# A change to a kernel

A Trainium2 kernel in raw Bass. Each change is traced through the code before it is run; then its result is given, and at the end why.

## The inputs

From the reference program:

~~~python
kernel_name = 'mk_gnn_resnorm_d2_gnn_r8_3d297f'
~~~

The reference program's inputs, by name, type and shape:

~~~text
x: float32 [6250, 256]
src: int32 [100000]
dst: int32 [100000]
L0_gnn_Wq: float32 [256, 256]
L0_gnn_Wk: float32 [256, 256]
L0_gnn_Wv: float32 [256, 256]
L0_gnn_ln_g: float32 [256]
L0_gnn_ln_b: float32 [256]
L0_gnn_W1: float32 [256, 1024]
L0_gnn_b1: float32 [1024]
L0_gnn_prelu_alpha: float32 [1024]
L0_gnn_W2: float32 [1024, 256]
L0_gnn_b2: float32 [256]
L1_gnn_W: float32 [256, 256]
L1_gnn_b: float32 [256]
~~~

## The kernel

This version passes the check below. Parts that the changes do not touch are left out, as marked.

~~~python
from contextlib import ExitStack
import concourse.bass as bass
from concourse import mybir
ALU = mybir.AluOpType
ACT = mybir.ActivationFunctionType
AX = mybir.AxisListType
F32 = mybir.dt.float32
BF16 = mybir.dt.bfloat16
I32 = mybir.dt.int32
P = 128
N_NODES, F, HEADS = 6250, 256, 8
DH = F // HEADS
N_EDGES = 100000
HID = 4 * F
HC = HID // P
FC = F // P
BIG = 1.0e30
EPS = 1e-5
WINS = -(-N_NODES // P)
WINS_PAD = WINS + 1
NODES_PAD = WINS_PAD * P
NO_NODE = WINS * P
TILES = -(-N_EDGES // P)
TROWS = 112
TPR = -(-TILES // TROWS)
TILES_PAD = TROWS * TPR
GS = 4
RING = 4
LAP = GS * RING
assert LAP * HEADS == P
SLOTS = -(-(TILES + WINS - 1) // (2 * LAP)) * 2 * LAP
SLOTS_TAB = -(-SLOTS // P) * P
SC = SLOTS_TAB // P
LAPS = SLOTS // LAP
AW = F + HEADS + 1
RW = F + AW
ENDS = 2 * LAP + 1
assert SLOTS % (2 * LAP) == 0 and SLOTS_TAB >= SLOTS + LAP and TILES_PAD >= TILES
def wait(eng, sem, value):
    if not isinstance(value, int) or value > 0:
        eng.wait_ge(sem, value)
def laps(eng, body, count):
    body(0, False)
    with eng.Fori(1, count - 1) as i:
        body(i, False)
    body(count - 1, True)
class Shared:
    def __init__(self, nc, life):
        self.nc, self.life = nc, life
    def sb(self, name, shape, dt, life):
        return life.enter_context(self.nc.sbuf_tensor(name, shape, dt))
    def ps(self, name, shape, dt, life):
        return life.enter_context(self.nc.psum_tensor(name, shape, dt))
    def sem(self, name):
        return self.life.enter_context(self.nc.semaphore(name))
def build(nc, x, xT, edges, wqkv, ln_g, ln_b, w1, b1, alpha, w2, b2, wT, bl, out):
    with ExitStack() as top:
# ... lines 58 to 60 left out
        e.kv_rows = nc.dram_tensor("kv_rows", (NODES_PAD, 2 * F), F32).ap()
        e.x1_rows = nc.dram_tensor("x1_rows", (WINS * P, F), F32).ap()
        e.cut_rows = nc.dram_tensor("cut_rows", (SLOTS_TAB, P + 1), F32).ap()
        e.src_idx = e.sb("src_idx", [P, SLOTS_TAB], I32, top)
        e.neg_loc = e.sb("neg_loc", [P, SLOTS_TAB], F32, top)
        e.win_at = e.sb("win_at", [P, SLOTS_TAB], I32, top)
        e.iota_f = e.sb("iota_f", [P, P], F32, top)
        e.ident_f = e.sb("ident_f", [P, P], F32, top)
        e.ident_b = e.sb("ident_b", [P, P], BF16, top)
        e.eps_col = e.sb("eps_col", [P, 1], F32, top)
        e.stage = e.sb("stage", [P, 2, RING, GS], I32, top)
# ... lines 72 to 87 left out
def build_tables(nc, e):
    with ExitStack() as ctx:
# ... lines 90 to 130 left out
        def _(sp):
            sp.dma_start(ed[:], e.edges.rearrange("(p t) c -> p t c", p=TROWS)).then_inc(ed_in, 16)
            sp.wait_ge(tab_d, 23)
            sp.dma_start(e.cut_rows.rearrange("(c p) r -> p c r", p=P), cut[:]).then_inc(cut_out, 16)
            sp.wait_ge(cut_out, 16)
        @block.gpsimd
        def _(pool):
# ... lines 138 to 145 left out
            pool.iota(e.iota_f[:], [[1, P]], base=0, channel_multiplier=0,
                      allow_small_or_imprecise_dtypes=True).then_inc(consts, 1)
            pool.memset(e.ident_f[:], 0.0).then_inc(consts, 1)
            pool.memset(e.head_eq[:], 1.0).then_inc(consts, 1)
            pool.memset(e.eps_col[:], EPS).then_inc(consts, 1)
# ... lines 151 to 160 left out
            pool.affine_select(e.head_eq[:].rearrange("p (h s) -> p h s", s=LAP),
                               e.head_eq[:].rearrange("p (h s) -> p h s", s=LAP),
                               [[LAP, HEADS], [0, LAP]], ALU.is_ge, 0.0, base=LAP - 1,
                               channel_multiplier=-1).then_inc(consts, 1)
            pool.wait_ge(tab_d, 14)
# ... lines 166 to 170 left out
        def _(dve):
            done = [0]
            def step(ins):
                done[0] += 1
                ins.then_inc(tab_d, 1)
                dve.wait_ge(tab_d, done[0])
# ... lines 177 to 207 left out
            step(dve.tensor_scalar(cut[:, :, 1:P], cut[:, :, 1:P], -BIG, None, ALU.mult))
            step(dve.tensor_tensor(end_diag[:], e.ident_f[:].unsqueeze(1).unsqueeze(1).to_broadcast([P, 2, SC, P]),
                                   key[:, :, P - 1::1 - P].rearrange("p c e -> p e c").unsqueeze(3).to_broadcast(
                                       [P, 2, SC, P]), ALU.mult))
            dve.wait_ge(tab_pe, 4)
            half = SLOTS_TAB // 2
            for n in range(2):
                cols = slice(n * half, (n + 1) * half)
                step(dve.tensor_copy(e.win_at[:, cols], ps_row[:, n, 0:half]))
            for c in range(SC):
                dve.wait_ge(tab_pe, 5 + c)
                step(dve.tensor_copy(e.src_idx[:, c * P:(c + 1) * P], ps_t[:, c % 4, 0, :]))
                step(dve.tensor_scalar(e.neg_loc[:, c * P:(c + 1) * P], ps_t[:, c % 4, 1, :], -1.0, None, ALU.mult))
            step(dve.tensor_copy(e.ident_b[:], e.ident_f[:]))
            step(dve.tensor_reduce(e.slot_sel[:], e.ident_f[:].rearrange("p (h s) -> p s h", s=LAP),
                                   AX.X, ALU.add))
            dve.wait_ge(tab_pe, 5 + SC)
# ... lines 225 to 244 left out
            step(dve.tensor_scalar(e.apart[:], e.apart[:], -BIG, None, ALU.mult))
            step(dve.tensor_scalar(first_win[:], e.win_at[:, 0:SLOTS:LAP], -float(P), -1.0, ALU.mult, ALU.add))
            step(dve.tensor_tensor(e.first_loc[:], end_key[:, 1, 0:SLOTS:LAP], first_win[:], ALU.add))
        @block.tensor
        def _(pe):
# ... lines 250 to 271 left out
            for c in range(SC):
                if c >= 4:
                    pe.wait_ge(tab_d, 26 + 2 * (c - 3))
                pe.transpose(ps_t[:, c % 4, 0, :], src_f[:, c, :], e.ident_f[:])
                pe.transpose(ps_t[:, c % 4, 1, :], loc_f[:, c, :], e.ident_f[:]).then_inc(tab_pe, 1)
            pe.wait_ge(tab_d, 26 + 2 * SC)
            flat = end_diag[:].rearrange("p e c n -> p (e c n)")
# ... lines 279 to 282 left out
QB = 5
QLAPS = WINS_PAD // (2 * QB)
Q_SCALE = float(F) ** -0.5
def project(nc, e):
    assert WINS_PAD % (2 * QB) == 0 and Q_SCALE == 2.0 ** -4
    with ExitStack() as ctx:
        xt = e.sb("xt", [P, 2, FC, QB * P], F32, ctx)
# ... lines 290 to 303 left out
        def _(sp):
            def load(i, b):
                wait(sp, projected, (2 * i + b - 1) * QB)
                sp.dma_start(xt[:, b], xT_v[:, :, bass.ds((2 * i + b) * (QB * P), QB * P)]).then_inc(xt_in[b], 16)
            def store(i, b):
                sp.wait_ge(kv_copied, (2 * i + b + 1) * QB)
                sp.dma_start(kv_v[:, bass.ds((2 * i + b) * QB, QB), :], kv_sb[:, b]).then_inc(kv_stored[b], 16)
            def lap(i, last):
                for b in range(2):
                    store(i, b)
                    if not last:
                        load(i + 1, b)
# ... lines 316 to 341 left out
        def _(act):
            def lap(i, last):
                for b in range(2):
                    wait(act, kv_stored[b], 16 * i)
                    for m in range(QB):
                        done = (2 * i + b) * QB + m
                        par = (b * QB + m) % 2
                        act.wait_ge(projected, done + 1)
                        act.activation(kv_sb[:, b, m, :], ps_kv[:, par, :], ACT.Copy).then_inc(kv_copied, 1)
            laps(act, lap, QLAPS)
        @block.vector
        def _(dve):
            def lap(i, last):
                for t in range(2 * QB):
                    done = 2 * QB * i + t
                    dve.wait_ge(projected, done + 1)
                    dve.tensor_scalar(e.q_all[:, bass.ds(done * F, F)], ps_q[:, t % 2, 0:F], Q_SCALE, None,
                                      ALU.mult).then_inc(q_kept, 1)
            laps(dve, lap, QLAPS)
def edge_laps(eng, turn):
    turn(0, 0, 2)
    turn(0, 1, 2)
    with eng.Fori(1, LAPS // 2 - 1) as i:
        turn(i, 0, 2)
        turn(i, 1, 2)
    turn(LAPS // 2 - 1, 0, 1)
    turn(LAPS // 2 - 1, 1, 0)
def following(i, par, by):
    return (i + (par + by) // 2, (par + by) % 2)
def edge_attention(nc, e):
    with ExitStack() as ctx:
        kv = e.sb("kv", [P, 2, RING, GS, RW], F32, ctx)
        hot_s = e.sb("hot_s", [P, 2, GS, P], BF16, ctx)
        hot_t = e.sb("hot_t", [P, 2, GS, P], F32, ctx)
        hot_m = e.sb("hot_m", [P, 2, GS, P], F32, ctx)
        score = e.sb("score", [P, HEADS, LAP], F32, ctx)
        below = e.sb("below", [P, HEADS, LAP], F32, ctx)
        cut = e.sb("cut_in", [P, 2, P + 1], F32, ctx)
        run = e.sb("run", [P, P], F32, ctx)
        run_b = e.sb("run_b", [P, P], F32, ctx)
        top_m = e.sb("top_m", [P, P], F32, ctx)
        spread = e.sb("spread", [P, ENDS], F32, ctx)
        cand = e.sb("cand", [P, 2, ENDS], F32, ctx)
        end_max = e.sb("end_max", [P, 2], F32, ctx)
        drop = e.sb("drop", [P, 2], F32, ctx)
        node_hot = e.sb("node_hot", [P, P], F32, ctx)
        head_drop = e.sb("head_drop", [P, HEADS], F32, ctx)
        rescale = e.sb("rescale", [P, HEADS], F32, ctx)
        ps_hot = e.ps("ps_hot", [P, 2, GS, P], BF16, ctx)
        ps_lap = e.ps("ps_lap", [P, 512], F32, ctx)
        ps_q = e.ps("ps_q2", [P, 2, 2, F], F32, ctx)
        ps_sum = e.ps("ps_sum", [P, GS, 512], F32, ctx)
        turned_score = ps_lap[:, 0:P]
        turned_m = ps_lap[:, P:2 * P]
        all_ends = ps_lap[:, 2 * P:2 * P + ENDS]
        node_drop = ps_lap[:, 3 * P:3 * P + HEADS]
        staged = e.sem("staged")
        rows_in = [[e.sem(f"rows_in{b}{g}") for g in range(RING)] for b in range(2)]
        pool_turns = e.sem("pool_turns")
        act_turns = e.sem("act_turns")
        cut_in = [e.sem("cut_in0"), e.sem("cut_in1")]
        cleared = e.sem("cleared")
        s_far = e.sem("s_far")
        hot_s_made = e.sem("hot_s_made")
        hot_turned = e.sem("hot_turned")
        hot_t_copied = e.sem("hot_t_copied")
        q_picked = e.sem("q_picked")
        multiplied = e.sem("multiplied")
        scored = e.sem("scored")
        score_turned = e.sem("score_turned")
        spread_made = e.sem("spread_made")
        ends_spread = e.sem("ends_spread")
# ... lines 414 to 417 left out
        m_turned = e.sem("m_turned")
        below_made = e.sem("below_made")
        exps_put = e.sem("exps_put")
        drop_rows_made = e.sem("drop_rows_made")
# ... lines 422 to 428 left out
        block = ctx.enter_context(nc.Block())
        def group_no(i, par, g):
            return (2 * i + par) * RING + g
        @block.sync
        def _(sp):
            def turn(i, par, left):
                wait(sp, m_made, 2 * i + par - 1)
                for h in range(HEADS):
                    sp.dma_start(cut[h * LAP:(h + 1) * LAP, par, :],
                                 e.cut_rows[bass.ds((2 * i + par) * LAP, LAP), :]).then_inc(cut_in[par], 16)
            edge_laps(sp, turn)
        @block.gpsimd
        def _(pool):
            def turn(i, par, left):
                for g in range(RING):
                    n = group_no(i, par, g)
                    pool.wait_ge(staged, n + 1)
                    wait(pool, summed, GS * (n - 2 * RING + 1))
                    pool.sem_inc(pool_turns, 1)
                    for j in range(GS):
                        pool.indirect_dma_start(out=kv[:, par, g, j, 0:2 * F], out_offset=None, in_=e.kv_rows[:, :],
                                                in_offset=bass.IndirectOffsetOnAxis(ap=e.stage[:, par, g, j:j + 1],
                                                                                    axis=0)
                                                ).then_inc(rows_in[par][g], 16)
            edge_laps(pool, turn)
        @block.scalar
        def _(act):
            def stage_lap(i, par):
                for g in range(RING):
                    wait(act, rows_in[par][g], 16 * GS * i)
                    act.sem_inc(act_turns, 1)
                    act.activation(e.stage[:, par, g, :], e.src_idx[:, bass.ds(group_no(i, par, g) * GS, GS)],
                                   ACT.Copy).then_inc(staged, 1)
            def make_hot(i, par, g, hot, far, made, free_sem, free_value):
                n = group_no(i, par, g)
                wait(act, free_sem, free_value)
                act.sem_inc(act_turns, 1)
                for j in range(GS):
                    ins = act.activation(hot[:, g % 2, j, :], e.iota_f[:], ACT.Abs,
                                         bias=e.neg_loc[:, bass.ds(n * GS + j, 1)])
                ins.then_inc(far, 1)
                act.wait_ge(far, n + 1)
                act.activation(hot[:, g % 2], hot[:, g % 2], ACT.Relu, bias=1.0, scale=-1.0).then_inc(made, 1)
            def hot_for_score(i, par, g):
                make_hot(i, par, g, hot_s, s_far, hot_s_made, hot_turned, group_no(i, par, g) - 1)
            def hot_for_sum(i, par, g):
                make_hot(i, par, g, hot_m, m_far, hot_m_made, summed, GS * (group_no(i, par, g) - 1))
            def copy_turned(i, par, g):
                n = group_no(i, par, g)
                act.wait_ge(hot_turned, n + 1)
                wait(act, q_picked, 2 * (n - 1))
                act.activation(hot_t[:, g % 2], ps_hot[:, g % 2], ACT.Copy).then_inc(hot_t_copied, 1)
            def exps(i, par):
                lap = 2 * i + par
                act.wait_ge(dropped, lap + 1)
                act.activation(drop[:, 1:2], drop[:, 0:1], ACT.Exp).then_inc(drop_exp, 1)
                act.wait_ge(below_made, lap + 1)
                act.activation(kv[:, par].rearrange("p g j w -> p (g j) w")[:, :, 2 * F:2 * F + HEADS],
                               below[:].rearrange("p h s -> p s h"), ACT.Exp).then_inc(exps_put, 1)
            def prepare(i, par, g):
                hot_for_score(i, par, g)
                copy_turned(i, par, g)
            def turn(i, par, left):
                for g in range(RING):
                    hot_for_sum(i, par, g)
                    if g < RING - 1:
                        if left:
                            prepare(*following(i, par, 1), g + 1)
                    elif left > 1:
                        prepare(*following(i, par, 2), 0)
                if left > 1:
                    stage_lap(*following(i, par, 2))
                if left:
                    exps(*following(i, par, 1))
            stage_lap(0, 0)
            stage_lap(0, 1)
            for g in range(RING):
                prepare(0, 0, g)
            prepare(0, 1, 0)
            act.wait_ge(cleared, 3)
            exps(0, 0)
            edge_laps(act, turn)
        @block.vector
        def _(dve):
            regs = [dve.alloc_register(f"sum_win{j}") for j in range(GS)]
            lap_reg = dve.alloc_register("lap_win")
            LAP_STEPS = 6
            def score_group(i, par, g):
                n = group_no(i, par, g)
                dve.wait_ge(rows_in[par][g], 16 * GS * (i + 1))
                for half in range(2):
                    dve.wait_ge(q_picked, 2 * n + half + 1)
                    rows = kv[:, par, g, 2 * half:2 * half + 2, 0:F]
                    dve.tensor_tensor(rows, rows, ps_q[:, half], ALU.mult).then_inc(multiplied, 1)
                if g == 0:
                    wait(dve, below_made, 2 * i + par)
                dve.wait_ge(multiplied, 2 * n + 2)
                dve.tensor_reduce(score[:, :, g * GS:(g + 1) * GS].rearrange("p h j -> p j h"),
                                  kv[:, par, g, :, 0:F].rearrange("p j (h d) -> p j h d", d=DH),
                                  AX.X, ALU.add).then_inc(scored, 1)
            def weigh_group(i, par, g):
                if g == 0:
                    dve.wait_ge(exps_put, 2 * i + par + 1)
                rows = kv[:, par, g, :, F:2 * F].rearrange("p j (h d) -> p j h d", d=DH)
                dve.tensor_tensor(rows, rows,
                                  kv[:, par, g, :, 2 * F:2 * F + HEADS].unsqueeze(3).to_broadcast([P, GS, HEADS, DH]),
                                  ALU.mult).then_inc(weighed, 1)
            def add_slots(i, par, g, slots):
                n = group_no(i, par, g)
                for j in slots:
                    if j == 0:
                        dve.reg_load(regs, e.win_at[0:1, bass.ds(n * GS, GS)])
                    win = dve.snap(regs[j], min_val=0, max_val=WINS_PAD - 1)
                    dve.wait_ge(summed, GS * n + j + 1)
                    wait(dve, added, GS * n + j)
                    dst = e.acc[:, bass.ds(win * AW, AW)]
                    dve.tensor_tensor(dst, dst, ps_sum[:, j, 0:AW], ALU.add).then_inc(added, 1)
            def own_ends(i, par):
                lap = 2 * i + par
                dve.wait_ge(cut_in[par], 16 * HEADS * (i + 1))
                dve.wait_ge(score_turned, lap + 1)
                dve.tensor_tensor_scan(run[:], cut[:, par, 0:P], turned_score, -BIG, ALU.add,
                                       ALU.max).then_inc(lap_d, 1)
                dve.tensor_tensor_scan(run_b[:, ::-1], cut[:, par, P:0:-1], turned_score[:, ::-1], -BIG, ALU.add,
                                       ALU.max).then_inc(lap_d, 1)
                dve.wait_ge(lap_d, LAP_STEPS * lap + 2)
                dve.tensor_scalar(spread[:, 0:LAP], e.slot_sel[:], run[:, P - 1:P], None,
                                  ALU.mult).then_inc(lap_d, 1)
                dve.tensor_scalar(spread[:, LAP:2 * LAP], e.slot_sel[:], run_b[:, 0:1], None,
                                  ALU.mult).then_inc(spread_made, 1)
            def maxima(i, par):
                lap = 2 * i + par
                dve.wait_ge(ends_spread, lap + 1)
                dve.tensor_tensor(cand[:], e.apart[:, bass.ds(lap, 1)].rearrange("p l a b -> p (l a) b"),
                                  all_ends.unsqueeze(1).to_broadcast([P, 2, ENDS]), ALU.add).then_inc(lap_d, 1)
                dve.wait_ge(lap_d, LAP_STEPS * lap + 4)
                dve.tensor_reduce(end_max[:], cand[:], AX.X, ALU.max).then_inc(lap_d, 1)
                dve.wait_ge(lap_d, LAP_STEPS * lap + 5)
                dve.tensor_tensor_scan(run[:], cut[:, par, 0:P], turned_score, end_max[:, 0:1], ALU.add,
                                       ALU.max).then_inc(lap_d, 1)
                dve.scalar_tensor_tensor(drop[:, 0:1], all_ends[:, ENDS - 1:ENDS], end_max[:, 0:1],
                                         e.goes_on[:, bass.ds(lap, 1)], ALU.subtract, ALU.mult).then_inc(dropped, 1)
                dve.wait_ge(lap_d, LAP_STEPS * lap + 6)
                dve.tensor_tensor_scan(top_m[:, ::-1], cut[:, par, P:0:-1], run[:, ::-1], end_max[:, 1:2], ALU.add,
                                       ALU.max).then_inc(m_made, 1)
                dve.wait_ge(m_made, lap + 1)
                dve.tensor_tensor(spread[:, ENDS - 1:ENDS], top_m[:, P - 1:P], e.slot_sel[:, LAP - 1:LAP],
                                  ALU.mult).then_inc(rescale_d, 1)
            def take_maxima(i, par):
                lap = 2 * i + par
                dve.wait_ge(m_turned, lap + 1)
                dve.tensor_tensor(below[:].rearrange("p h s -> p (h s)"), score[:].rearrange("p h s -> p (h s)"),
                                  turned_m, ALU.subtract).then_inc(below_made, 1)
                dve.tensor_scalar(node_hot[:], e.iota_f[:], e.first_loc[:, bass.ds(lap, 1)], None,
                                  ALU.is_equal).then_inc(rescale_d, 1)
                dve.wait_ge(drop_exp, lap + 1)
                own = e.ident_f[:, 0:P:LAP]
                dve.scalar_tensor_tensor(head_drop[:], own, drop[:, 1:2], own, ALU.mult,
                                         ALU.subtract).then_inc(drop_rows_made, 1)
            RESCALE_STEPS = 5
            def bring_down(i, par):
                lap = 2 * i + par
                dve.wait_ge(node_dropped, lap + 1)
                dve.reg_load(lap_reg, e.win_at[0:1, bass.ds(lap * LAP, 1)])
                win = dve.snap(lap_reg, min_val=0, max_val=WINS_PAD - 1)
                dve.tensor_scalar(rescale[:], node_drop, 1.0, None, ALU.add).then_inc(rescale_d, 1)
                dve.wait_ge(rescale_d, RESCALE_STEPS * lap + 3)
                wait(dve, added, LAP * lap)
                sums = e.acc[:, bass.ds(win * AW, F)].rearrange("p (h d) -> p h d", d=DH)
                dve.tensor_tensor(sums, sums, rescale[:].unsqueeze(2).to_broadcast([P, HEADS, DH]),
                                  ALU.mult).then_inc(rescale_d, 1)
                exps = e.acc[:, bass.ds(win * AW + F, HEADS)]
                dve.tensor_tensor(exps, exps, rescale[:], ALU.mult).then_inc(rescale_d, 1)
                dve.wait_ge(rescale_d, RESCALE_STEPS * lap + 5)
            def turn(i, par, left):
                nxt = following(i, par, 1)
                bring_down(i, par)
                for g in range(RING):
                    if left:
                        score_group(*nxt, g)
                    weigh_group(i, par, g)
                    if g > 0:
                        add_slots(i, par, g - 1, range(GS))
                if left:
                    own_ends(*nxt)
                add_slots(i, par, RING - 1, range(0, 2))
                if left:
                    maxima(*nxt)
                add_slots(i, par, RING - 1, range(2, GS))
                if left:
                    take_maxima(*nxt)
            dve.memset(e.acc[:], 0.0).then_inc(cleared, 1)
            dve.memset(kv[:, :, :, :, RW - 1:RW], 1.0).then_inc(cleared, 1)
            dve.memset(spread[:], 0.0).then_inc(cleared, 1)
            dve.wait_ge(cleared, 3)
            for g in range(RING):
                score_group(0, 0, g)
            own_ends(0, 0)
            maxima(0, 0)
            take_maxima(0, 0)
            edge_laps(dve, turn)
        @block.tensor
        def _(pe):
            regs = [pe.alloc_register(f"pick_win{j}") for j in range(GS)]
            def turn_hot(i, par, g):
                n = group_no(i, par, g)
                pe.wait_ge(hot_s_made, n + 1)
                wait(pe, hot_t_copied, n - 1)
                for j in range(GS):
                    mm = pe.transpose(ps_hot[:, g % 2, j, :], hot_s[:, g % 2, j, :], e.ident_b[:])
                mm.then_inc(hot_turned, 1)
            def pick_q(i, par, g):
                n = group_no(i, par, g)
                pe.reg_load(regs, e.win_at[0:1, bass.ds(n * GS, GS)])
                pe.wait_ge(hot_t_copied, n + 1)
                for half in range(2):
                    wait(pe, multiplied, 2 * n + half - 1)
                    for j in range(2 * half, 2 * half + 2):
                        win = pe.snap(regs[j], min_val=0, max_val=WINS_PAD - 1)
                        mm = pe.matmul(ps_q[:, half, j % 2, :], hot_t[:, g % 2, j, :],
                                       e.q_all[:, bass.ds(win * F, F)], start=True, stop=True)
                    mm.then_inc(q_picked, 1)
            def sum_group(i, par, g):
                n = group_no(i, par, g)
                pe.wait_ge(hot_m_made, n + 1)
                pe.wait_ge(weighed, n + 1)
                for j in range(GS):
                    wait(pe, added, GS * (n - 1) + j + 1)
                    pe.matmul(ps_sum[:, j, 0:AW], hot_m[:, g % 2, j, :], kv[:, par, g, j, F:RW],
                              start=True, stop=True).then_inc(summed, 1)
            def turn_score(i, par):
                lap = 2 * i + par
                pe.wait_ge(scored, RING * (lap + 1))
                wait(pe, below_made, lap)
                pe.transpose(turned_score, score[:].rearrange("p h s -> p (h s)"), e.ident_f[:]).then_inc(score_turned, 1)
            def spread_ends(i, par):
                pe.wait_ge(spread_made, 2 * i + par + 1)
                pe.matmul(all_ends, e.head_eq[:], spread[:], start=True, stop=True).then_inc(ends_spread, 1)
            def turn_m(i, par):
                lap = 2 * i + par
                pe.wait_ge(m_made, lap + 1)
                pe.transpose(turned_m, top_m[:], e.ident_f[:]).then_inc(m_turned, 1)
            def drop_nodes(i, par):
                pe.wait_ge(drop_rows_made, 2 * i + par + 1)
                pe.matmul(node_drop, node_hot[:], head_drop[:], start=True, stop=True).then_inc(node_dropped, 1)
            def turn(i, par, left):
                nxt = following(i, par, 1)
                for g in range(RING):
                    if left:
                        if g < RING - 1:
                            turn_hot(*nxt, g + 1)
                        if g > 0:
                            pick_q(*nxt, g)
                    sum_group(i, par, g)
                if left:
                    turn_score(*nxt)
                    if left > 1:
                        turn_hot(*following(i, par, 2), 0)
                    spread_ends(*nxt)
                    if left > 1:
                        pick_q(*following(i, par, 2), 0)
                    turn_m(*nxt)
                    drop_nodes(*nxt)
            pe.wait_ge(cleared, 3)
            turn_hot(0, 0, 0)
            for g in range(RING):
                if g < RING - 1:
                    turn_hot(0, 0, g + 1)
                pick_q(0, 0, g)
            turn_score(0, 0)
            turn_hot(0, 1, 0)
            spread_ends(0, 0)
            pick_q(0, 1, 0)
            turn_m(0, 0)
            drop_nodes(0, 0)
            edge_laps(pe, turn)
def edge_mean(nc, e):
    with ExitStack() as ctx:
        r_buf = e.sb("r_buf", [P, RING, GS, F], F32, ctx)
        hot = e.sb("hot", [P, 2, GS, P], F32, ctx)
        ps_sum = e.ps("ps_mean", [P, 2, GS, 512], F32, ctx)
        staged = e.sem("r_staged")
        rows_in = [e.sem(f"r_rows_in{g}") for g in range(RING)]
        pool_turns = e.sem("r_pool_turns")
        act_turns = e.sem("r_act_turns")
        cleared = e.sem("r_cleared")
        far = e.sem("r_far")
# ... lines 716 to 720 left out
        def _(pool):
            def lap(i, last):
                for g in range(RING):
                    n = i * RING + g
                    pool.wait_ge(staged, n + 1)
                    wait(pool, summed, GS * (n - RING + 1))
                    pool.sem_inc(pool_turns, 1)
                    for j in range(GS):
                        pool.indirect_dma_start(out=r_buf[:, g, j, :], out_offset=None, in_=e.x1_rows[:, :],
                                                in_offset=bass.IndirectOffsetOnAxis(ap=e.stage[:, 0, g, j:j + 1],
                                                                                    axis=0)
                                                ).then_inc(rows_in[g], 16)
            laps(pool, lap, LAPS)
        @block.scalar
        def _(act):
            def stage_group(i, g):
                act.activation(e.stage[:, 0, g, :], e.src_idx[:, bass.ds(i * LAP + g * GS, GS)],
                               ACT.Copy).then_inc(staged, 1)
            def lap(i, last):
                for g in range(RING):
                    n = i * RING + g
                    wait(act, summed, GS * (n - 1))
                    act.sem_inc(act_turns, 1)
                    for j in range(GS):
                        ins = act.activation(hot[:, g % 2, j, :], e.iota_f[:], ACT.Abs,
                                             bias=e.neg_loc[:, bass.ds(n * GS + j, 1)])
                    ins.then_inc(far, 1)
                    act.wait_ge(far, n + 1)
                    act.activation(hot[:, g % 2], hot[:, g % 2], ACT.Relu, bias=1.0, scale=-1.0).then_inc(hot_made, 1)
                    if g == 0:
                        wait(act, rows_in[RING - 1], 16 * GS * i)
                        act.sem_inc(act_turns, 1)
                        stage_group(i, RING - 1)
                    elif not last:
                        act.wait_ge(rows_in[g - 1], 16 * GS * (i + 1))
                        act.sem_inc(act_turns, 1)
                        stage_group(i + 1, g - 1)
            for g in range(RING - 1):
# ... lines 759 to 761 left out
        def _(dve):
            regs = [dve.alloc_register(f"mean_win{j}") for j in range(GS)]
            def lap(i, last):
                for g in range(RING):
                    n = i * RING + g
                    dve.reg_load(regs, e.win_at[0:1, bass.ds(n * GS, GS)])
                    for j in range(GS):
                        win = dve.snap(regs[j], min_val=0, max_val=WINS_PAD - 1)
                        dve.wait_ge(summed, GS * n + j + 1)
                        wait(dve, added, GS * n + j)
                        dst = e.acc[:, bass.ds(win * AW, F)]
                        dve.tensor_tensor(dst, dst, ps_sum[:, g % 2, j, 0:F], ALU.add).then_inc(added, 1)
            dve.memset(e.acc[:], 0.0).then_inc(cleared, 1)
# ... lines 775 to 777 left out
        def _(pe):
            def lap(i, last):
                for g in range(RING):
                    n = i * RING + g
                    pe.wait_ge(rows_in[g], 16 * GS * (i + 1))
                    pe.wait_ge(hot_made, n + 1)
                    wait(pe, added, GS * (n - 1))
                    for j in range(GS):
                        pe.matmul(ps_sum[:, g % 2, j, 0:F], hot[:, g % 2, j, :], r_buf[:, g, j, :],
                                  start=True, stop=True).then_inc(summed, 1)
            laps(pe, lap, LAPS)
PAIRS = -(-WINS // 2)
NLAPS = (PAIRS - 1) // 2
assert 2 * NLAPS == PAIRS - 1 and WINS % 2 == 1
def pair_laps(eng, body):
    body(0, 0, 2, 2, 2)
    body(1, 1, 2, 2, 2)
    with eng.Fori(1, NLAPS - 1) as i:
        body(2 * i, 0, 2, 2, 2)
        body(2 * i + 1, 1, 2, 2, 2)
    body(PAIRS - 3, 0, 2, 2, 1)
    body(PAIRS - 2, 1, 2, 1, 0)
    body(PAIRS - 1, 0, 1, 0, 0)
LN_STEPS = 7
def layer_norm(dve, step, dst, src, mv, stats, nw, settled, var_ready, std_ready, count):
    for w in range(nw):
        step(dve.bn_stats(stats[:, w, :], src[:, w, :]), w == nw - 1)
    dve.sem_inc(settled, 1)
    for w in range(nw):
        step(dve.bn_aggr(mv[:, w, 0:2], stats[:, w, :]), w == nw - 1)
    dve.sem_inc(var_ready, 1)
    dve.wait_ge(std_ready, count)
    step(dve.reciprocal(mv[:, 0:nw, 3:4], mv[:, 0:nw, 2:3]))
    for w in range(nw):
        step(dve.tensor_scalar(dst[:, w, :], src[:, w, :], mv[:, w, 0:1], mv[:, w, 3:4],
                               ALU.subtract, ALU.mult), w == nw - 1)
def root(act, mv, nw, eps_col, var_ready, std_ready, count):
    act.wait_ge(var_ready, count)
    act.activation(mv[:, 0:nw, 2:3], mv[:, 0:nw, 1:2], ACT.Sqrt, bias=eps_col).then_inc(std_ready, 1)
def node_ffn(nc, e):
    with ExitStack() as ctx:
# ... lines 819 to 828 left out
        hid = e.sb("hid", [P, HC, 2 * P], F32, ctx)
        zr = e.sb("zr", [P, 2, HEADS], F32, ctx)
        t0 = e.sb("t0", [P, 2, F], F32, ctx)
        mv = e.sb("mv", [P, 2, 4], F32, ctx)
# ... lines 833 to 858 left out
        def _(sp):
            sp.dma_start(w1_sb[:], e.w1.rearrange("(c p) n -> p c n", p=P)).then_inc(par_in, 16)
            sp.dma_start(w2_sb[:], e.w2.rearrange("(c p) n -> p c n", p=P)).then_inc(par_in, 16)
            for k, col in enumerate((e.b1, e.alpha)):
                sp.dma_start(cols[:, k, :], col).then_inc(par_in, 16)
            for k, row in enumerate((e.ln_g, e.ln_b, e.b2)):
                sp.dma_start(rows[:, k, :], row.to_broadcast([P, F])).then_inc(par_in, 16)
            def body(n, par, nw, nxt, nxt2):
                wait(sp, x1_made, n - 1)
                sp.dma_start(x_in[:, par, 0:nw, :], x_v[:, bass.ds(2 * n, nw), :]).then_inc(x_ld[par], 16)
            pair_laps(sp, body)
        @block.gpsimd
        def _(pool):
            def body(n, par, nw, nxt, nxt2):
                pool.wait_ge(x1_made, n + 1)
                pool.dma_start(x1_v[:, bass.ds(2 * n, nw), :], x1_s[:, bass.ds(2 * n, nw), :]).then_inc(x1_out, 16)
            pair_laps(pool, body)
            pool.wait_ge(x1_out, 16 * PAIRS)
        @block.vector
        def _(dve):
            done = [0]
            def pre(n, par, nw, step):
                root_no = 3 * n - 1 if not isinstance(n, int) or n > 0 else 1
                a = e.acc[:, bass.ds(2 * n * AW, nw * AW)].rearrange("p (w a) -> p w a", a=AW)
                h = t0[:, 0:nw]
                step(dve.tensor_scalar(zr[:, 0:nw], a[:, :, F:F + HEADS], 0.5, None, ALU.max))
                step(dve.reciprocal(zr[:, 0:nw], zr[:, 0:nw]))
                step(dve.tensor_tensor(h.rearrange("p w (h d) -> p w h d", d=DH),
                                       a[:, :, 0:F].rearrange("p w (h d) -> p w h d", d=DH),
                                       zr[:, 0:nw].unsqueeze(3).to_broadcast([P, nw, HEADS, DH]), ALU.mult))
                dve.wait_ge(x_ld[par], 8 * (n - par) + 16)
                step(dve.tensor_tensor(h, h, x_in[:, par, 0:nw], ALU.add))
                layer_norm(dve, step, h, h, mv, stats, nw, settled, var_ready, std_ready, root_no)
                step(dve.tensor_tensor(h, h, rows[:, 0:1, :].to_broadcast([P, nw, F]), ALU.mult))
                step(dve.tensor_tensor(rst[:, par, 0:nw], h, rows[:, 1:2, :].to_broadcast([P, nw, F]), ALU.add))
                dve.sem_inc(rst_made, 1)
            def prelu(n, nw):
                wait(dve, ffn_mm, n)
                for hc in range(HC):
                    dve.wait_ge(relu_d, HC * n + hc + 1)
                    dve.scalar_tensor_tensor(hid[:, hc, 0:nw * P], relu_n[:, hc, 0:nw * P], neg[:, 1, hc:hc + 1],
                                             relu_p[:, hc, 0:nw * P], ALU.mult, ALU.add).then_inc(hid_made, 1)
# ... lines 901 to 915 left out
            def counted(base):
                k = [0]
                def step(ins, last=True):
                    k[0] += 1
                    ins.then_inc(vec_d, 1)
                    if last:
                        dve.wait_ge(vec_d, base + k[0])
                return step
            PRE = 6 + LN_STEPS
            POST = 4 + 2 * LN_STEPS
            FEWER = 3
            def body(n, par, nw, nxt, nxt2):
                if not isinstance(n, int) or n > 0:
                    post(n - 1, 1 - par, 2, counted(1 + (n + 1) * PRE + (n - 1) * POST - (0 if nxt else FEWER)))
                prelu(n, nw)
                if nxt:
                    pre(n + 1, 1 - par, nxt, counted(1 + (n + 1) * PRE + n * POST))
# ... lines 933 to 943 left out
        def _(act):
            act.wait_ge(neg_made, 1)
            act.wait_ge(par_in, 16 * 7)
            def relus(n, nw, chunks):
                for hc in chunks:
                    act.wait_ge(hid_mm, HC * n + hc + 1)
                    if hc == 0:
                        wait(act, hid_made, HC * n)
                    act.activation(relu_p[:, hc, 0:nw * P], ps_h[:, hc % 4, 0:nw * P], ACT.Relu,
                                   bias=cols[:, 0, hc:hc + 1])
                    act.activation(relu_n[:, hc, 0:nw * P], ps_h[:, hc % 4, 0:nw * P], ACT.Relu,
                                   bias=neg[:, 0, hc:hc + 1], scale=-1.0).then_inc(relu_d, 1)
            def copy_turned(n, par, nw):
                act.wait_ge(rst_turned, n + 1)
                act.activation(rst_t[:, par, :, 0:nw * P], ps_tr[:, :, 0:nw * P], ACT.Copy).then_inc(rst_copied, 1)
            def take_root(nw, count):
                root(act, mv, nw, e.eps_col[:], var_ready, std_ready, count)
            def body(n, par, nw, nxt, nxt2):
                later = not isinstance(n, int) or n > 0
                relus(n, nw, range(0, 3))
                if later:
                    take_root(2, 3 * n)
                relus(n, nw, range(3, 6))
                if later:
                    take_root(2, 3 * n + 1)
                relus(n, nw, range(6, HC))
                if nxt:
                    take_root(nxt, 3 * n + 2)
                    copy_turned(n + 1, 1 - par, nxt)
# ... lines 973 to 980 left out
            def turn(n, par, nw):
                pe.wait_ge(rst_made, n + 1)
                for w in range(nw):
                    for c in range(FC):
                        mm = pe.transpose(ps_tr[:, c, w * P:(w + 1) * P], rst[:, par, w, c * P:(c + 1) * P],
                                          e.ident_f[:])
                mm.then_inc(rst_turned, 1)
# ... lines 988 to 1006 left out
def node_out(nc, e):
    with ExitStack() as ctx:
# ... lines 1009 to 1035 left out
        def _(sp):
            sp.dma_start(wt_sb[:], e.wT.rearrange("(c p) n -> p c n", p=P)).then_inc(par_in, 16)
            sp.dma_start(bl_row[:, 0, :], e.bl.to_broadcast([P, F])).then_inc(par_in, 16)
            def body(n, par, nw, nxt, nxt2):
                sp.wait_ge(res_made, n + 1)
                if nw == 2:
                    sp.dma_start(out_v[:, bass.ds(2 * n, 2), :], res[:, par]).then_inc(res_out[par], 16)
                else:
                    rest = N_NODES - full
                    sp.dma_start(e.out[full:N_NODES, :], res[0:rest, par, 0, :]).then_inc(res_out[par], 16)
# ... lines 1046 to 1049 left out
        def _(dve):
            STEPS = 1 + LN_STEPS
            def take_mean(n, par, nw):
                wait(dve, mean_turned, n - 1)
                for w in range(nw):
                    ins = dve.tensor_scalar(mean[:, par, w, :], e.acc[:, bass.ds((2 * n + w) * AW, F)],
                                            e.cnt_rec[:, bass.ds(2 * n + w, 1)], None, ALU.mult)
                ins.then_inc(mean_made, 1)
            def body(n, par, nw, nxt, nxt2):
                k = [0]
                def step(ins, last=True):
                    k[0] += 1
                    ins.then_inc(vec_d, 1)
                    if last:
                        dve.wait_ge(vec_d, n * STEPS + k[0])
# ... lines 1065 to 1080 left out
        def _(act):
            def copy_turned(n, par, nw):
                act.wait_ge(mean_turned, n + 1)
                wait(act, y_mm, n - 1)
                act.activation(mean_t[:, par, :, 0:nw * P], ps_tr[:, par, :, 0:nw * P],
                               ACT.Copy).then_inc(mean_copied, 1)
            def body(n, par, nw, nxt, nxt2):
                if nxt:
                    copy_turned(n + 1, 1 - par, nxt)
                root(act, mv, nw, e.eps_col[:], var_ready, std_ready, n + 1)
            copy_turned(0, 0, 2)
            pair_laps(act, body)
# ... lines 1093 to 1095 left out
            def turn(n, par, nw):
                pe.wait_ge(mean_made, n + 1)
                wait(pe, mean_copied, n - 1)
                for w in range(nw):
                    for c in range(FC):
                        mm = pe.transpose(ps_tr[:, par, c, w * P:(w + 1) * P], mean[:, par, w, c * P:(c + 1) * P],
                                          e.ident_f[:])
                mm.then_inc(mean_turned, 1)
            def body(n, par, nw, nxt, nxt2):
                if nxt:
                    turn(n + 1, 1 - par, nxt)
                pe.wait_ge(mean_copied, n + 1)
                wait(pe, y_read, n - 1)
                for w in range(nw):
                    for c in range(FC):
                        mm = pe.matmul(ps_y[:, par, w, 0:F], mean_t[:, par, c, w * P:(w + 1) * P], wt_sb[:, c, :],
                                       start=(c == 0), stop=(c == FC - 1))
                mm.then_inc(y_mm, 1)
            turn(0, 0, 2)
            pair_laps(pe, body)
_INS = ["x", "xT", "edges", "wqkv", "ln_g", "ln_b", "w1", "b1", "alpha", "w2", "b2", "wT", "bl"]
def kernel(**inputs):
# ... lines 1118 to 1145 left out
    args = [nc.dram_tensor(f"in_{k}", arrays[f"in_{k}"].shape, mybir.dt.from_np(arrays[f"in_{k}"].dtype),
                           kind="ExternalInput").ap() for k in _INS]
    args.append(nc.dram_tensor("out_0", (N_NODES, F), F32, kind="ExternalOutput").ap())
# ... lines 1149 to 1152 left out
~~~

## The check

Each version is built for the chip and then run in the instruction-level simulator with its race detector on. The run must end, and the outputs must be finite and agree with the reference within bounds. A version can fail by a data race, a semaphore race, a deadlock, NaN or inf, wrong values, a read of memory that it has not written, or a refusal by the build. The simulator fills memory that was never written with NaN and refuses most reads of bytes that still belong to an earlier tile. The race detector takes semaphore waits and drains, with what follows from them, as order. Queue order serves between TensorE's matmuls and transposes, except in the row-tile case below; on another engine it does not order a compute instruction's write after an earlier compute instruction's read, whatever the distance. It also counts as data races, when nothing orders them, two engines on one PSUM bank and 32-partition quadrant, reads included; two matmuls from different row tiles of one tiling mode into one bank and quadrant; and two Pool instructions in which different Q7 cores both read or both write the same 16 partitions, the cores being counted from each operand's start partition. A wait on an engine's compute instruction covers its earlier compute instructions. Most reads of SBUF or PSUM bytes last written under another tensor's name are refused, padding included.

## Change 1, to the kernel above

~~~diff
--- before.py
+++ after.py
@@ -368,13 +368,16 @@
     turn(LAPS // 2 - 1, 1, 0)
 def following(i, par, by):
     return (i + (par + by) // 2, (par + by) % 2)
+def ahead(i, par, g, by):
+    n = par * RING + g + by
+    return (i + n // (2 * RING), n // RING % 2, n % RING)
 def edge_attention(nc, e):
     with ExitStack() as ctx:
         kv = e.sb("kv", [P, 2, RING, GS, RW], F32, ctx)
         hot_s = e.sb("hot_s", [P, 2, GS, P], BF16, ctx)
         hot_t = e.sb("hot_t", [P, 2, GS, P], F32, ctx)
         hot_m = e.sb("hot_m", [P, 2, GS, P], F32, ctx)
-        score = e.sb("score", [P, HEADS, LAP], F32, ctx)
+        score = e.sb("score", [P, 2, HEADS, LAP], F32, ctx)
         below = e.sb("below", [P, HEADS, LAP], F32, ctx)
         cut = e.sb("cut_in", [P, 2, P + 1], F32, ctx)
         run = e.sb("run", [P, P], F32, ctx)
@@ -442,7 +445,7 @@
             def turn(i, par, left):
                 for g in range(RING):
                     n = group_no(i, par, g)
-                    pool.wait_ge(staged, n + 1)
+                    pool.wait_ge(staged, 2 * i + par + 1)
                     wait(pool, summed, GS * (n - 2 * RING + 1))
                     pool.sem_inc(pool_turns, 1)
                     for j in range(GS):
@@ -456,9 +459,9 @@
             def stage_lap(i, par):
                 for g in range(RING):
                     wait(act, rows_in[par][g], 16 * GS * i)
-                    act.sem_inc(act_turns, 1)
-                    act.activation(e.stage[:, par, g, :], e.src_idx[:, bass.ds(group_no(i, par, g) * GS, GS)],
-                                   ACT.Copy).then_inc(staged, 1)
+                act.sem_inc(act_turns, 1)
+                act.activation(e.stage[:, par].rearrange("p g j -> p (g j)"),
+                               e.src_idx[:, bass.ds((2 * i + par) * LAP, LAP)], ACT.Copy).then_inc(staged, 1)
             def make_hot(i, par, g, hot, far, made, free_sem, free_value):
                 n = group_no(i, par, g)
                 wait(act, free_sem, free_value)
@@ -485,26 +488,26 @@
                 act.wait_ge(below_made, lap + 1)
                 act.activation(kv[:, par].rearrange("p g j w -> p (g j) w")[:, :, 2 * F:2 * F + HEADS],
                                below[:].rearrange("p h s -> p s h"), ACT.Exp).then_inc(exps_put, 1)
-            def prepare(i, par, g):
-                hot_for_score(i, par, g)
-                copy_turned(i, par, g)
             def turn(i, par, left):
-                for g in range(RING):
-                    hot_for_sum(i, par, g)
-                    if g < RING - 1:
-                        if left:
-                            prepare(*following(i, par, 1), g + 1)
-                    elif left > 1:
-                        prepare(*following(i, par, 2), 0)
                 if left > 1:
                     stage_lap(*following(i, par, 2))
+                for g in range(RING):
+                    after = RING * (left + 1) - 1 - g
+                    if after >= 7:
+                        hot_for_score(*ahead(i, par, g, 7))
+                    if after >= 6:
+                        copy_turned(*ahead(i, par, g, 6))
+                    if after >= 1:
+                        hot_for_sum(*ahead(i, par, g, 1))
                 if left:
                     exps(*following(i, par, 1))
             stage_lap(0, 0)
             stage_lap(0, 1)
-            for g in range(RING):
-                prepare(0, 0, g)
-            prepare(0, 1, 0)
+            hot_for_score(0, 0, 0)
+            for n in range(6):
+                hot_for_score(*ahead(0, 0, n, 1))
+                copy_turned(*ahead(0, 0, n, 0))
+            hot_for_sum(0, 0, 0)
             act.wait_ge(cleared, 3)
             exps(0, 0)
             edge_laps(act, turn)
@@ -513,17 +516,19 @@
             regs = [dve.alloc_register(f"sum_win{j}") for j in range(GS)]
             lap_reg = dve.alloc_register("lap_win")
             LAP_STEPS = 6
-            def score_group(i, par, g):
+            def multiply_group(i, par, g):
                 n = group_no(i, par, g)
                 dve.wait_ge(rows_in[par][g], 16 * GS * (i + 1))
                 for half in range(2):
                     dve.wait_ge(q_picked, 2 * n + half + 1)
                     rows = kv[:, par, g, 2 * half:2 * half + 2, 0:F]
                     dve.tensor_tensor(rows, rows, ps_q[:, half], ALU.mult).then_inc(multiplied, 1)
+            def score_group(i, par, g):
+                n = group_no(i, par, g)
                 if g == 0:
-                    wait(dve, below_made, 2 * i + par)
+                    wait(dve, below_made, 2 * i + par - 1)
                 dve.wait_ge(multiplied, 2 * n + 2)
-                dve.tensor_reduce(score[:, :, g * GS:(g + 1) * GS].rearrange("p h j -> p j h"),
+                dve.tensor_reduce(score[:, par, :, g * GS:(g + 1) * GS].rearrange("p h j -> p j h"),
                                   kv[:, par, g, :, 0:F].rearrange("p j (h d) -> p j h d", d=DH),
                                   AX.X, ALU.add).then_inc(scored, 1)
             def weigh_group(i, par, g):
@@ -533,11 +538,10 @@
                 dve.tensor_tensor(rows, rows,
                                   kv[:, par, g, :, 2 * F:2 * F + HEADS].unsqueeze(3).to_broadcast([P, GS, HEADS, DH]),
                                   ALU.mult).then_inc(weighed, 1)
-            def add_slots(i, par, g, slots):
+            def add_slots(i, par, g):
                 n = group_no(i, par, g)
-                for j in slots:
-                    if j == 0:
-                        dve.reg_load(regs, e.win_at[0:1, bass.ds(n * GS, GS)])
+                dve.reg_load(regs, e.win_at[0:1, bass.ds(n * GS, GS)])
+                for j in range(GS):
                     win = dve.snap(regs[j], min_val=0, max_val=WINS_PAD - 1)
                     dve.wait_ge(summed, GS * n + j + 1)
                     wait(dve, added, GS * n + j)
@@ -577,7 +581,7 @@
             def take_maxima(i, par):
                 lap = 2 * i + par
                 dve.wait_ge(m_turned, lap + 1)
-                dve.tensor_tensor(below[:].rearrange("p h s -> p (h s)"), score[:].rearrange("p h s -> p (h s)"),
+                dve.tensor_tensor(below[:].rearrange("p h s -> p (h s)"), score[:, par].rearrange("p h s -> p (h s)"),
                                   turned_m, ALU.subtract).then_inc(below_made, 1)
                 dve.tensor_scalar(node_hot[:], e.iota_f[:], e.first_loc[:, bass.ds(lap, 1)], None,
                                   ALU.is_equal).then_inc(rescale_d, 1)
@@ -602,19 +606,22 @@
                 dve.wait_ge(rescale_d, RESCALE_STEPS * lap + 5)
             def turn(i, par, left):
                 nxt = following(i, par, 1)
-                bring_down(i, par)
                 for g in range(RING):
                     if left:
+                        if g > 0:
+                            multiply_group(*nxt, g)
                         score_group(*nxt, g)
+                    if g == 0:
+                        bring_down(i, par)
                     weigh_group(i, par, g)
                     if g > 0:
-                        add_slots(i, par, g - 1, range(GS))
+                        add_slots(i, par, g - 1)
                 if left:
                     own_ends(*nxt)
-                add_slots(i, par, RING - 1, range(0, 2))
-                if left:
+                    if left > 1:
+                        multiply_group(*following(i, par, 2), 0)
                     maxima(*nxt)
-                add_slots(i, par, RING - 1, range(2, GS))
+                add_slots(i, par, RING - 1)
                 if left:
                     take_maxima(*nxt)
             dve.memset(e.acc[:], 0.0).then_inc(cleared, 1)
@@ -622,8 +629,10 @@
             dve.memset(spread[:], 0.0).then_inc(cleared, 1)
             dve.wait_ge(cleared, 3)
             for g in range(RING):
+                multiply_group(0, 0, g)
                 score_group(0, 0, g)
             own_ends(0, 0)
+            multiply_group(0, 1, 0)
             maxima(0, 0)
             take_maxima(0, 0)
             edge_laps(dve, turn)
@@ -633,7 +642,7 @@
             def turn_hot(i, par, g):
                 n = group_no(i, par, g)
                 pe.wait_ge(hot_s_made, n + 1)
-                wait(pe, hot_t_copied, n - 1)
+                wait(pe, hot_t_copied, n)
                 for j in range(GS):
                     mm = pe.transpose(ps_hot[:, g % 2, j, :], hot_s[:, g % 2, j, :], e.ident_b[:])
                 mm.then_inc(hot_turned, 1)
@@ -660,7 +669,7 @@
                 lap = 2 * i + par
                 pe.wait_ge(scored, RING * (lap + 1))
                 wait(pe, below_made, lap)
-                pe.transpose(turned_score, score[:].rearrange("p h s -> p (h s)"), e.ident_f[:]).then_inc(score_turned, 1)
+                pe.transpose(turned_score, score[:, par].rearrange("p h s -> p (h s)"), e.ident_f[:]).then_inc(score_turned, 1)
             def spread_ends(i, par):
                 pe.wait_ge(spread_made, 2 * i + par + 1)
                 pe.matmul(all_ends, e.head_eq[:], spread[:], start=True, stop=True).then_inc(ends_spread, 1)
@@ -674,31 +683,25 @@
             def turn(i, par, left):
                 nxt = following(i, par, 1)
                 for g in range(RING):
-                    if left:
-                        if g < RING - 1:
-                            turn_hot(*nxt, g + 1)
-                        if g > 0:
-                            pick_q(*nxt, g)
+                    after = RING * (left + 1) - 1 - g
+                    if after >= 5:
+                        pick_q(*ahead(i, par, g, 5))
+                    if after >= 6:
+                        turn_hot(*ahead(i, par, g, 6))
+                    if left and g == RING - 1:
+                        turn_score(*nxt)
                     sum_group(i, par, g)
                 if left:
-                    turn_score(*nxt)
-                    if left > 1:
-                        turn_hot(*following(i, par, 2), 0)
                     spread_ends(*nxt)
-                    if left > 1:
-                        pick_q(*following(i, par, 2), 0)
                     turn_m(*nxt)
                     drop_nodes(*nxt)
             pe.wait_ge(cleared, 3)
             turn_hot(0, 0, 0)
-            for g in range(RING):
-                if g < RING - 1:
-                    turn_hot(0, 0, g + 1)
-                pick_q(0, 0, g)
+            for n in range(5):
+                pick_q(*ahead(0, 0, n, 0))
+                turn_hot(*ahead(0, 0, n, 1))
             turn_score(0, 0)
-            turn_hot(0, 1, 0)
             spread_ends(0, 0)
-            pick_q(0, 1, 0)
             turn_m(0, 0)
             drop_nodes(0, 0)
             edge_laps(pe, turn)
~~~

### Trace

1. The hunks in order:
- New helper `ahead(i, par, g, by)`. `score` gains a parity dimension (HEADS*LAP*4 = 512 more bytes per partition).
- Pool: waits `staged >= 2i+par+1`, one count per lap. `stage_lap`: four rows_in waits, then one ACTIVATE over 16 columns.
- ACT turn: `stage_lap` moves to the front; hot_s leads by 7 groups, the hot_t copy by 6, hot_m by 1. The prologue is rewritten.
- DVE: `score_group` splits into `multiply_group` and `score_group`; the `below_made` wait is loosened by one; `add_slots` is whole; `bring_down` moves after the first score; `multiply_group` of lap+2 group 0 sits before `maxima`.
- PE: the `turn_hot` wait is tightened to `hot_t_copied >= n`; pick leads by 5, turn_hot by 6; `turn_score` comes before the last `sum_group`.

2. `ahead`: with n = par*4+g+by, (0,1,3,7) gives n=14, hence (i+1, 1, 2). The group number is 8(i+1)+4+2 = 8i+14. Correct, and with i a loop value only ints are added.

3. Range guards: `after = RING*(left+1)-1-g`. left=2: 11..8, all true. left=1: 7,6,5,4 for g=0..3. The last group is current+after, so by=7 holds at g=0 only, by=6 at g=0,1, by=5 at g=0..2. left=0: 3,2,1,0, so by=1 runs for g=0..2. Every group up to the end is covered once.
ACT prologue: hot_s 0..6, copies 0..5, hot_m 0. Turn 0, g=0: hot_s 7, copy 6, hot_m 1. Continuous. PE prologue: turn 0; (pick 0, turn 1)...(pick 4, turn 5). Turn 0: pick 5, turn 6, sum 0. Continuous.

4. hot_s slot: `make_hot` of n waits `hot_turned >= n-1`, so group n-2 is turned. ACT prologue: hot_s 0,1, copy 0, hot_s 2 (turned >= 1), copy 1, and so on. PE `turn_hot` n now needs `hot_t_copied >= n`, i.e. group n-1 copied; copy n-1 precedes hot_s n+1 on ACT and needs turned >= n. No circle.

5. Why tighten? ps_hot is BF16 [2,GS,P] = 2048 bytes, one bank for both parities. ACT reading parity 0 while PE writes parity 1 would collide. PE turn n waits for copy n-1, and copy n waits for turn n, so the bank alternates strictly.

6. hot_t slot: copy n waits `q_picked >= 2(n-1)`, picks 0..n-2 done. In the prologue, copy 5 needs pick 3. pick n waits `multiplied >= 2n+half-1`: pick 3 half 0 needs 5, half 1 needs 6, so multiply groups 0..2. DVE does these in its prologue after rows_in. ps_q is [2,2,F]: each half is 2048 bytes, one bank. pick n half 0 waits 2n-1 (half 0 of n-1 multiplied); half 1 waits 2n. Sound.

7. Prologue deadlock? PE: pick 4 needs multiplied 7 and 8 (group 3, in the DVE loop), then turn 5 needs copy 4 on ACT; copy 4 waits q_picked >= 6 (pick 2). turn_hot 5 also needs hot_s 5, made before copy 4 and waiting turned >= 4. Fine. Then PE `turn_score` needs scored 4, `spread_ends` needs own_ends. DVE `multiply_group(0,1,0)` is group 4, q_picked 9 and 10: picked in the PE prologue. `maxima` waits ends_spread. ACT: hot_s 6 waits turned >= 5 (group 4), copy 5 waits turned 6 and q_picked 8. Then hot_m 0, `cleared`, exps(0,0) waits dropped 1. No circle.
PE waits `cleared` 3 first; DVE sets it unaided.

8. Steady state, turn L. PE: g=0 pick 4L+5, turn 4L+6, sum 4L. pick 4L+5 needs multiplied 8L+9 and 8L+10: group 4L+4, multiplied in the DVE prologue or in turn L-1 before maxima. It also needs copy 4L+5, ACT's g=3 of turn L-1. turn_hot 4L+6 needs hot_s 4L+6 (same ACT turn L-1) and copy 4L+5.
DVE g=0: score 4L+4, `bring_down` (node_dropped L+1, from the PE end of turn L-1), weigh 4L (exps_put L+1). g=1: multiply 4L+5 needs pick 4L+5, which needs no later DVE action. Next, score, weigh 4L+1, add group 4L, needing sum 4L, needing hot_m 4L.
PE g=1: pick 4L+6 needs multiplied of 4L+5 and copy 4L+6. ACT g=0 makes hot_s 4L+7 (turned >= 4L+6, group 4L+5), then copy 4L+6 (turned 4L+7, from PE g=0; q_picked >= 2(4L+5): pick 4L+4). Good.
ACT hot_m 4L+1 waits summed >= 16L, all of group 4L-1. Good.

9. PE g=3: pick 4L+8, turn_hot 4L+9, `turn_score(L+1)`, then sum 4L+3. pick 4L+8 half 1 needs multiplied 8L+16: group 4L+7, DVE g=3 first action, which needs pick 4L+7 (PE g=2) and rows. Does DVE reach g=3 without PE g=3? At g=2 it adds group 4L+1, needing PE sum 4L+1. Yes. turn_score needs scored 4(L+2), DVE g=3 score, before add 4L+2. Then `own_ends` waits score_turned, issued before sum 4L+3; sum 4L+3 waits weighed 4L+4, issued by DVE g=3, and added >= 4(4L+2)+j+1 = group 4L+2's slots, which DVE adds at g=3 before own_ends. No circle.
DVE then: own_ends, multiply 4L+8 (pick 4L+8 given), maxima needs ends_spread L+2, issued by PE after sum 4L+3, whose added need is met. Then add group 4L+3, take_maxima. turn_m needs m_made.

10. ACT at the start of turn L: `stage_lap(L+2)` waits rows_in[par][g] >= 64i' with i' = i+1, meaning lap L's gathers are complete: required before DVE scored it. Pool lap L+2 then waits `staged >= L+3`: the count is 1 per lap, and L+2 is the (L+3)th. Pool g waits summed 4(n-7) = group n-8 summed, so kv slots are free. Does the early staging stall? DVE `multiply 4L+8` in turn L needs lap L+2 rows of g=0: Pool needs group 4L summed, PE g=0 of turn L. Met before.
Staging WAR: the indirect DMA reads e.stage; completion of rows_in covers it. Semaphore race: rows_in[par][g] for lap L+2 can begin only after staged, hence after that wait. For ACT it is exact.

11. Is the pool's `rows_in` increment ordered with the DVE wait 64(i+1)? The next increments come at lap+2 of that parity and need summed of the group, which needs weighed, after DVE's wait. But multiply 4L+8 at turn L waits for par=L%2 group 0, i+2: fine.

12. kv writes across engines: the gather fills 0:2F once group n-8 is summed. It overwrites 0:F, whose last reader is score_group's reduce, before weighed in DVE order; a wait on weighed by PE covers the earlier reduce. exps(L+1) writes 2F:2F+HEADS for the other parity, previously read by PE for L-1 as part of F:RW. ACT holds a summed wait: hot_m 4L+4 at g=3 waits summed >= 4(4L+3). Good. exps(0,0) follows `cleared`.

13. `below` WAR: take_maxima(L+1) writes below, read by ACT exps(L). Ordering: DVE waited exps_put L+1 in weigh g=0. Drop: `dropped` writes drop[:,0:1] after exps_put too. head_drop: rewritten in take_maxima(L+1); its PE reader drop_nodes(L) was waited for by bring_down(L), node_dropped L+1. Still earlier in the turn.

14. `score` parity: score(L+1) with g=0 waits below_made >= L for lap L+1 (`2i+par-1`), meaning take_maxima(L-1) has read that half. The PE reader turn_score(L-1) is covered by score_turned, waited in own_ends. Reading score in take_maxima(L+1): scored was waited by PE, then score_turned by DVE. Good.

15. ps_lap bank: turned_score, turned_m, all_ends and node_drop share one 2 KiB bank. In the old order `turn_score` came after every sum. PE turn_score(L+1) waits scored 4(L+2) and below_made L+1. DVE's last ps_lap read before it is `bring_down(L)` reading node_drop: now after score g=0 but before score g=3. rescale_d was waited on DVE and scored g=3 comes later, so the PE wait on scored covers it. The maxima reads are covered by m_made, take_maxima's by below_made. all_ends read by the `dropped` instruction: m_made comes later and covers it.
Does PE write ps_lap while DVE reads? After turn_score, own_ends scans, and spread_ends waits spread_made. maxima(L+1) follows ends_spread; turn_m waits m_made; take_maxima follows m_turned. drop_nodes waits drop_rows_made, after the below read. Nothing else reads the bank.

16. `bring_down` moved: reads of acc need `added >= 16L`, done. The add 4L follows rescale_d 5L+5. rescale_d counts: the two from maxima and take_maxima for lap L come before +3. score_group in between increments `scored` only. lap_d waits: multiply between own_ends and maxima increments `multiplied`. Lap_d +4 counts: 2 scans, spread and cand = 4. Good.
`spread` written by own_ends(L+1): PE's read by spread_ends(L) is covered by ends_spread. spread[:,ENDS-1], written with rescale_d in maxima(L), is read by PE after spread_made(L+1); it is an earlier DVE instruction, so covered.
`cut` load for L+2 waits m_made; unchanged.

17. ps_sum add_slots: each bank j is read after summed 4n+j+1, and PE rewrites bank j after added 4(n-1)+j+1. DVE reads bank j while PE writes j+1, another bank. `added` self-waits persist. reg_load is now first in each call; snap runs per j.

18. PSUM total: ps_hot 1, ps_lap 1, ps_q 2, ps_sum 4 = 8 banks, unchanged. SBUF: +512 bytes; the total cannot be formed from the printed lines (e.acc, q_all are left out). Known terms: kv 2*4*4*777*4 = 99,456; q_all 50*256*4 = 51,200; acc 49 or 50*265*4, about 53,000 (width inferred); together near 203,656, and kv's neighbours hot_s 2,048, hot_t 4,096, hot_m 4,096 already take that to about 213,900. src_idx, neg_loc and win_at at SLOTS_TAB add more.

19. Correction of RW and step 18: AW = 256+8+1 = 265, RW = 521, so kv is 32*521*4 = 66,688. TILES=782, SLOTS = ceil(830/32)*32 = 832, SLOTS_TAB 896: three tables 10,752. Apart, if it is F32, 52*2*33*4 = 13,728. Sum: 66,688+51,200+53,000+10,752+13,728+10,240 (hots) = 205,608. Score 1,024, below 512, cut 1,032, run, run_b, top_m, node_hot 2,048, iota, ident_f, head_eq 1,536, ident_b 256, stage 128, cand 264, spread 132, small items about 800. With `apart` in F32 the total is near 213,300, against about 208 KiB. q_all and acc widths are inferred, so acc at 49 windows (51,940) gives about 212,300. With `apart` in F32, the margin is within a few hundred bytes on uncertain terms.

20. In bytes, with acc at 50*265*4 = 53,000 and `apart` in F32: big five 195,368; hots 10,240 → 205,608; score+below+cut 1,024+512+1,032 = 2,568 → 208,176; four [P,P] 2,048 → 210,224; three constants 1,536+256+128 → 212,144; cand, spread, end_max, drop, head_drop, rescale 264+132+8+8+32+32 = 476 → 212,620; slot_sel 64, first_loc and goes_on 2*208, eps 4 → about 213,100. The `apart` shape is read from `p l a b` with a*ENDS: a 2×33 layout is forced by `to_broadcast([P, 2, ENDS])`. `bass.ds(lap,1)` needs LAPS=52. Each figure rests on unseen allocations; with 49 acc windows it is about 212,040. Padding slots index win_at up to WINS_PAD-1, so acc seems to need 50 windows. The allocator's usable limit could also lie above 208 KiB; the Trainium skill gives it only as ≈208 KiB.

21. Weighing. Synchronisation closes everywhere: the riskiest new access is turn_score's write to the ps_lap bank beside DVE reads, closed by `pe.wait_ge(scored, RING * (lap + 1))` and the below_made wait. The remaining doubt is the 512-byte growth of `score` against an almost full SBUF, which the left-out allocations prevent settling. The forecast is a pass, with a build refusal for space as the principal alternative.

Verdict before the run: it passes the check (chance of passing: 71 in 100).

### Result

The version passed the check.

## Why change 1 passed

A near version failed with a data race:

~~~text
PsumBankConflict: PSUM bank conflict (core 0): Activation READ(ps_hot) and the earlier PE WRITE(ps_hot) both use PSUM bank 0, partitions 0-31, and nothing orders them: the earlier instruction is PE instruction #257 and engine Activation is only synchronized with PE instructions through #253.
Prior Instruction I-4146 :  PE Matmult out=[dt.bfloat16@ps_hot_set+896:[[1024, 128], [1, 128]]] in=[dt.bfloat16@ident_b_set:[[128, 128], [1, 128]], dt.bfloat16@hot_s_set+896:[[1024, 128], [1, 128]]] start_tensor_calc=True stop_tensor_calc=True is_transpose=True tile_size=(128, 128) tile_position=(0, 0)  update:S[hot_turned]++1
[cut]
~~~

From that version to this one:

~~~diff
--- before.py
+++ after.py
@@ -643,5 +643,5 @@
                 n = group_no(i, par, g)
                 pe.wait_ge(hot_s_made, n + 1)
-                wait(pe, hot_t_copied, n - 1)
+                wait(pe, hot_t_copied, n)
                 for j in range(GS):
                     mm = pe.transpose(ps_hot[:, g % 2, j, :], hot_s[:, g % 2, j, :], e.ident_b[:])
@@ -685,8 +685,8 @@
                 for g in range(RING):
                     after = RING * (left + 1) - 1 - g
+                    if after >= 5:
+                        pick_q(*ahead(i, par, g, 5))
                     if after >= 6:
                         turn_hot(*ahead(i, par, g, 6))
-                    if after >= 5:
-                        pick_q(*ahead(i, par, g, 5))
                     if left and g == RING - 1:
                         turn_score(*nxt)
@@ -699,6 +699,6 @@
             turn_hot(0, 0, 0)
             for n in range(5):
+                pick_q(*ahead(0, 0, n, 0))
                 turn_hot(*ahead(0, 0, n, 1))
-                pick_q(*ahead(0, 0, n, 0))
             turn_score(0, 0)
             spread_ends(0, 0)
~~~

`ps_hot` is `[P, 2, GS, P]` in BF16: 2*4*128*2 = 2,048 bytes, so both parities share one bank. The skill's PSUM page makes a ScalarE read beside a TensorE write there a collision, whatever the columns.

The old ACT order (`hot_for_score`, then `copy_turned`, per group) made `hot_s_made >= n+1` cover the copy of group n-1. Now `hot_for_score` of group n comes before that copy, so this cover is gone, and `hot_t_copied >= n-1` reaches only copy n-2.

The near version shows the result. Its PE write at offset 896 = 512 + 3*128 is parity 1, last slot. Activation is synchronized through #253, four instructions before #257. That fits the adjacent prologue calls `turn_hot(0, 0, 0)` and `turn_hot(*ahead(0, 0, n, 1))`: likely the copy of group 0 against the transposes of group 1.

`wait(pe, hot_t_copied, n)` orders copy n-1 before transpose n, and `act.wait_ge(hot_turned, n + 1)` orders the other side. Placing `pick_q` of group n-1 first gives the same bound, because it waits for `hot_t_copied` n. By the printed waits either edit alone would suffice (not run).

On a chip. No chip run of this version is shown, and a pass in the simulator leaves that open.

The trace in hindsight. The forecast was right. Step 5 decided it: one 2,048-byte bank, strict alternation. It did not name the old cover through `hot_s_made`, nor that `pick_q` placed first gives the same bound. Step 21 ranked the `ps_lap` write as riskiest; the near run broke at `ps_hot`.

False: step 18, "kv 2*4*4*777*4 = 99,456". RW is 256+265 = 521, so kv takes 32*521*4 = 66,688 bytes, as step 19 corrects. The sums built on it, 203,656 and 213,900, fall with it.

The space totals of steps 19 and 20 rest on left-out allocations and a guessed `acc` width. The pass settles that the kernel fits the builder, but not which guess was off. It also settles the deadlock doubts of steps 7 to 9 for the simulator.

To carry over. When a software pipeline is re-skewed so that a producer runs ahead of a copy on the same engine, recheck which wait still covers that copy. If both buffer halves share one PSUM bank and 32-partition quadrant, the next TensorE write must be ordered after the other engine's read of the previous half.
